# A change to a kernel

A Trainium2 kernel in raw Bass. Each change is traced through the code before it is run; then its result is given, and at the end why.

## The inputs

From the reference program:

~~~python
kernel_name = 'mk_conv_preact_d1_conv_nchw768_a461b6'
_drawn_inputs = setup_inputs
def setup_inputs(seed: int = 0):
    np.random.seed(seed)
    _w = jnp.asarray
    def _rec_inputs():
        import jax
        import jax.numpy as jnp
        _gk = jax.random.key(seed)
        x = -0.0001538 + 1 * jax.random.normal(jax.random.fold_in(_gk, 1), (8, 768, 32, 32), jnp.float32)
        return x
    x = _rec_inputs()
    def _L0_conv_setup():
        import jax, jax.numpy as jnp
        import numpy as np
        HEADS = 12
        key = jax.random.key(seed)
        ks = jax.random.split(key, 5)
        B, C, H, W = (8, 768, 32, 32)
        s = 1.0 / np.sqrt(C)
        x = jax.random.normal(ks[0], (B, C, H, W), dtype=jnp.float32)
        Wq = jax.random.normal(ks[1], (C, C), dtype=jnp.float32) * s
        Wk = jax.random.normal(ks[2], (C, C), dtype=jnp.float32) * s
        Wv = jax.random.normal(ks[3], (C, C), dtype=jnp.float32) * s
        Wp = jax.random.normal(ks[4], (C, C), dtype=jnp.float32) * s
        return {'x': x, 'Wq': Wq, 'Wk': Wk, 'Wv': Wv, 'Wp': Wp}
    _L0_conv_all = _L0_conv_setup()
    _L0_conv_in = {k: v for k, v in _L0_conv_all.items() if k in ('Wq', 'Wk', 'Wv', 'Wp', )}
    del _L0_conv_all
    return {
        "x": x,
        "L0_conv_Wq": _L0_conv_in["Wq"],
        "L0_conv_Wk": _L0_conv_in["Wk"],
        "L0_conv_Wv": _L0_conv_in["Wv"],
        "L0_conv_Wp": _L0_conv_in["Wp"],
    }
def setup_inputs(seed=0):
    import zlib
    import numpy as np
    out = dict(_drawn_inputs(seed))
    spreads = {}
    factors = {}
    for name, (base, spread) in spreads.items():
        noise = np.random.default_rng([zlib.crc32(name.encode()), seed]).standard_normal(out[name].shape)
        drawn = base * np.exp(spread * noise) if base else spread * noise
        out[name] = jnp.asarray(drawn.astype(out[name].dtype))
    for name, factor in factors.items():
        out[name] = (out[name] * factor).astype(out[name].dtype)
    return out
~~~

## The kernel

This version passes the check below. Parts that the changes do not touch are left out, as marked.

~~~python
from contextlib import ExitStack
import concourse.bass as bass
from concourse import mybir
F32 = mybir.dt.float32
F32R = mybir.dt.float32r
I32 = mybir.dt.int32
ALU = mybir.AluOpType
ACT = mybir.ActivationFunctionType
AX = mybir.AxisListType
P = 128
BANK = 512
HEADS = 12
GROUPS = 32
EPS = 1e-5
def f32(ap):
    return ap.bitcast(F32)
class Shapes:
    def __init__(self, x):
        self.B, self.C, self.N = x.shape
        self.KT = self.C // P
        self.DH = self.C // HEADS
        self.HALVES = self.N // BANK
        self.MT = self.N // P
        self.NH = self.B * HEADS
def project_phase(nc, S, x, weights, ident_in, avg_in, wp_dram, q_dram, k_dram, v_dram, psum):
    B, C, N, KT, DH = S.B, S.C, S.N, S.KT, S.DH
    TP = 3
    WG = KT * KT // TP
    VC = C // 2
    VP = VC // P
    NT = BANK // P
    RING = 4
    PER_HALF = 2 * KT + 2 * NT
    NCH = C * N // P // BANK
    assert PER_HALF % RING == 0
    with ExitStack() as ctx:
        def sb(name, shape, dt=F32):
            return ctx.enter_context(nc.sbuf_tensor(name, shape, dt))
        def sem(name):
            return ctx.enter_context(nc.semaphore(name))
# ... lines 41 to 85 left out
        CHAIN = 5 + 3 * 4 + 1
        NEXT_AT = (0, 2)
        STATS_AT, AGGREGATE_AT = 11, 17
        def known(n):
            return isinstance(n, int)
        def wait(eng, s, n):
            if not (known(n) and n <= 0):
                eng.wait_ge(s, n)
        STORES = [sum(2 if g < 2 * KT else 1 for g in range(r, PER_HALF, RING)) for r in range(RING)]
# ... lines 95 to 107 left out
        def _(sp):
            sp.dma_start(ident[:], ident_in).then_inc(const_in, 16)
            sp.dma_start(avg[:], avg_in).then_inc(const_in, 16)
            for w in range(4):
                if w >= 1:
                    sp.wait_ge(w_turned, w * WG)
                sp.dma_start(w_nat, weights[w].rearrange("(o p) c -> p o c", p=P)).then_inc(w_in, 16)
                if w == 1:
                    sp.wait_ge(w_lo_done, WG)
                    for part, src in enumerate((wp_hi, wp_lo)):
                        sp.dma_start(wp_dram[part].rearrange("(k p) o -> p k o", p=P), f32(src)).then_inc(wp_out, 16)
            sp.wait_ge(w_turned, 4 * WG)
            sp.dma_start(x_raw[:], x_v[0]).then_inc(x_in, 16)
            def batch(b, last):
                for half in range(S.HALVES):
                    for g in range(PER_HALF):
                        r = g % RING
                        if half == 0 and g == NEXT_AT[0] + KT and not last:
                            sp.wait_ge(xn_made, (b + 1) * S.HALVES * KT)
                            sp.dma_start(x_raw[:], x_v[bass.ds(b + 1, 1)]).then_inc(x_in, 16)
                        sp.wait_ge(lo_done, (b * S.HALVES + half) * PER_HALF + g + 1)
                        if g < 2 * KT:
                            dst = q_dram if g < KT else k_dram
                            rows = bass.ds(b * C + g % KT * P, P)
                            for part in range(2):
                                sp.dma_start(dst[part, rows, half * BANK:(half + 1) * BANK],
                                             f32(stage[:, r, part * BANK:(part + 1) * BANK])).then_inc(stored[r], 16)
                        else:
                            nt, cg = (g - 2 * KT) // 2, (g - 2 * KT) % 2
                            sp.dma_start(v_dram[bass.ds(b * KT + cg * VP, VP), :, half * NT + nt, :].rearrange("j p d -> p j d"),
                                         f32(stage[:, r, 0:VC]).rearrange("p (j d) -> p j d", j=VP)).then_inc(stored[r], 16)
            all_batches(sp, batch)
            sp.wait_ge(wp_out, 32)
            for r in range(RING):
                sp.wait_ge(stored[r], 16 * STORES[r] * S.HALVES * B)
# ... lines 143 to 197 left out
        def _(act):
            for n in range(4 * WG):
                w, g = n // WG, n % WG
                kt, o0 = g // (KT // TP), g % (KT // TP) * TP
                cols = slice(o0 * P, (o0 + TP) * P)
                act.wait_ge(w_turned, n + 1)
                act.copy((wp_hi if w == 0 else w_hi[:, w - 1])[:, kt, cols], psum[:, n % RING, 0:TP * P]).then_inc(w_hi_done, 1)
            def normalise(unit, half, kt):
                wait(act, xn_lo_done, unit * KT + kt - 1)
                act.activation(xn[:, kt % 2, :], x_raw[:, kt, half * BANK:(half + 1) * BANK], ACT.Identity,
                               bias=shift[:, 0:1], scale=rs[:, 0:1]).then_inc(xn_made, 1)
            act.wait_ge(norm_done, 1)
            for kt in range(KT):
                normalise(0, 0, kt)
            def batch(b, last):
                for half in range(S.HALVES):
                    unit = b * S.HALVES + half
                    for g in range(PER_HALF):
                        r = g % RING
                        if g < 2 * KT:
                            act.wait_ge(group_done, unit * PER_HALF + g + 1)
                            wait(act, stored[r], stored_before(unit, g))
                            act.copy(stage[:, r, 0:BANK], psum[:, r, :]).then_inc(hi_done, 1)
                        kt = prepared(half, g)
                        if kt is not None and not (last and half == 1):
                            if half == 1 and kt == 0:
                                act.wait_ge(norm_done, b + 2)
                            normalise(unit + 1, 1 - half, kt)
            all_batches(act, batch)
        @block.vector
        def _(dve):
# ... lines 229 to 250 left out
            def deviation(b):
                dve.wait_ge(mean_ps, b + 1)
                link(dve.tensor_copy(mean[:], psum[:, RING, 0:1]), b, 2)
                link(dve.tensor_tensor(dev[:], mom[:, 0:1], mean[:], ALU.subtract), b, 3)
                dve.scalar_tensor_tensor(spread[:], dev[:], dev[:, 0:1], mom[:, 1:2], ALU.mult, ALU.add).then_inc(dev_done, 1)
            def inverse_root(b):
                dve.wait_ge(var_ps, b + 1)
                link(dve.tensor_scalar(var[:], psum[:, RING + 1, 0:1], EPS, None, ALU.add), b, 4)
                link(dve.tensor_scalar(yi[:], var[:].bitcast(I32), 1, None, ALU.arith_shift_right), b, 5)
                wait(dve, xn_made, b * S.HALVES * KT)
                link(dve.tensor_scalar(rs[:].bitcast(I32), yi[:], -1.0, float(0x5F3759DF), ALU.mult, ALU.add), b, 6)
                for n in range(4):
                    link(dve.scalar_tensor_tensor(t0[:], rs[:], rs[:, 0:1], var[:], ALU.mult, ALU.mult), b, 7 + 3 * n)
                    link(dve.tensor_scalar(t1[:], t0[:], -0.5, 1.5, ALU.mult, ALU.add), b, 8 + 3 * n)
                    link(dve.tensor_tensor(rs[:], rs[:], t1[:], ALU.mult), b, 9 + 3 * n)
                dve.scalar_tensor_tensor(shift[:], mean[:], -1.0, rs[:], ALU.mult, ALU.mult).then_inc(norm_done, 1)
            def split_x(unit, half, kt):
                n = unit * KT + kt + 1
                if kt == 0:
                    wait(dve, group_done, (unit - 1) * PER_HALF)
                dve.wait_ge(xn_made, n)
                dve.tensor_copy(xn_hi[:, half, kt, :], xn[:, kt % 2, :]).then_inc(xn_hi_done, 1)
                dve.wait_ge(xn_hi_done, n)
                dve.tensor_tensor(xn_lo[:, half, kt, :], xn[:, kt % 2, :], f32(xn_hi[:, half, kt, :]),
                                  ALU.subtract).then_inc(xn_lo_done, 1)
            for c in range(NCH):
                chunk(0, c)
# ... lines 278 to 281 left out
            for kt in range(KT):
                split_x(0, 0, kt)
            def batch(b, last):
                for half in range(S.HALVES):
                    unit = b * S.HALVES + half
                    for g in range(PER_HALF):
                        r = g % RING
                        if g < 2 * KT:
                            dve.wait_ge(hi_done, unit * 2 * KT + g + 1)
                            dve.tensor_tensor(stage[:, r, BANK:2 * BANK], psum[:, r, :], f32(stage[:, r, 0:BANK]),
                                              ALU.subtract).then_inc(lo_done, 1)
                        else:
                            dve.wait_ge(group_done, unit * PER_HALF + g + 1)
                            wait(dve, stored[r], stored_before(unit, g))
                            dve.tensor_copy(f32(stage[:, r, 0:VC]), psum[:, r, 0:VC]).then_inc(lo_done, 1)
                        kt = prepared(half, g)
                        if kt is not None and not (last and half == 1):
# ... lines 299 to 310 left out
                        elif g == 0:
                            inverse_root(b + 1)
            all_batches(dve, batch)
def attend_phase(nc, S, x, wp_dram, q_dram, k_dram, v_dram, o_dram, out, psum):
    B, C, N, KT, DH, MT = S.B, S.C, S.N, S.KT, S.DH, S.MT
    NP = B * KT
    SLOTS = 3
    EXPS = 3
    RING = 3
    BODY = KT
    LAG = KT + 1
    PEELED = 2 * BODY
    SCALE = float(DH) ** -0.5
    OUT_BY_STEP = (5, 4, 5, 4, 5, 4, 5, 4)
    UNITS_BY_STEP = ((1, 1, 0), (1, 1, 0), (0, 0, 1), (1, 1, 1), (1, 1, 0), (1, 1, 1), (1, 1, 0), (1, 0, 0))
    UNITS = 2 * MT
    EARLY = 4
    CHUNKS = 4
    SUMS_AT, UN_AT, SUM_COPY_AT, RECIP_AT, HIGH_AT = 1, 1, 2, 2, 6
    HALF_STEP = MT // 2 - 1
    ADDS = 2 * (MT - 1)
    GROUPS_OF = 2 * KT
    assert sum(OUT_BY_STEP) == 6 * KT and sum(OUT_BY_STEP[:MT // 2]) == 3 * KT
    assert sum(map(sum, UNITS_BY_STEP)) == UNITS and MT == 8 and 2 * DH == P
    assert BODY % SLOTS == 0 and (BODY * MT) % EXPS == 0 and (BODY * MT * 4) % RING == 0
    scores = psum[:, 0:RING, :]
    rows = psum[:, 3:5, :]
    heads = psum[:, 5:7, :]
    small = psum[:, 7, :]
    half_of = (slice(0, DH), slice(DH, P))
    with ExitStack() as ctx:
        def sb(name, shape, dt=F32):
            return ctx.enter_context(nc.sbuf_tensor(name, shape, dt))
        def sem(name):
            return ctx.enter_context(nc.semaphore(name))
        q = sb("q", [P, SLOTS, 2, N], F32R)
        k = sb("k", [P, SLOTS, 2, N], F32R)
        top = sb("top", [P, SLOTS, N], F32R)
        ones_r = sb("ones_r", [P, P], F32R)
        ones = sb("ones", [P, DH])
        v = sb("v", [P, SLOTS, MT, P])
        p_all = sb("p_all", [P, 2, EXPS, N])
        sums = sb("sums", [P, 2, 2, N])
        half_max = sb("half_max", [P, 2, 2, MT])
        neg_max = sb("neg_max", [P, 2, 2, MT], F32R)
        recip = sb("recip", [P, N])
        o = sb("o", [P, N])
        o_hi = sb("o_hi", [P, N], F32R)
        o_lo = sb("o_lo", [P, N], F32R)
# ... lines 360 to 363 left out
        a_last = [(q, k)[kt % 2][:, kt // 2, :, 0:BANK] for kt in range(KT)]
        wp_in = sem("wp_in")
        qk_in = [sem(f"qk_in{s}") for s in range(SLOTS)]
        v_in = [sem(f"v_in{s}") for s in range(SLOTS)]
        set_done = sem("set_done")
        top_in = sem("top_in")
        rows_ready = sem("rows_ready")
        max_done = sem("max_done")
        neg_done = sem("neg_done")
# ... lines 373 to 375 left out
        pv_done = sem("pv_done")
        sums_ready = sem("sums_ready")
        sum_copied = sem("sum_copied")
        recip_done = sem("recip_done")
        un_done = sem("un_done")
        o_done = sem("o_done")
        o_hi_done = sem("o_hi_done")
        o_lo_done = sem("o_lo_done")
        o_out = sem("o_out")
# ... lines 385 to 389 left out
        y_out = [sem(f"y_out{r}") for r in range(2)]
        def known(n):
            return isinstance(n, int)
        def wait(eng, s, n):
            if not (known(n) and n <= 0):
                eng.wait_ge(s, n)
        def all_pairs(eng, pair):
            for p in range(PEELED):
                pair(p, p % BODY, None)
            with eng.Fori(PEELED // BODY, NP // BODY - 1) as u:
                for m in range(BODY):
                    pair(u * BODY + m, m, u)
            for p in range(NP - BODY, NP):
                pair(p, p % BODY, None)
        def at_least(p, n):
            return not known(p) or p >= n
        def before(p, n):
            return not known(p) or p < n
        def turn(p, m, u):
            return p // SLOTS if u is None else u * (BODY // SLOTS) + m // SLOTS
        def after(p, m, u):
            return (p + 1, m + 1, u)
        def units(t):
            done = sum(map(sum, UNITS_BY_STEP[:t]))
            first, second, third = UNITS_BY_STEP[t]
            return (range(done, done + first), range(done + first, done + first + second),
                    range(done + first + second, done + first + second + third))
        SETS = 3
        block = ctx.enter_context(nc.Block())
        @block.sync
        def _(sp):
            def load_qk(p, e, scored):
                wait(sp, s_ready, scored)
                ch = bass.ds(p * P, P)
                sp.dma_start(f32(q[:, e, :, :]), q_dram[:, ch, :].rearrange("s p n -> p s n")).then_inc(qk_in[e], 16)
                sp.dma_start(f32(k[:, e, :, :]), k_dram[:, ch, :].rearrange("s p n -> p s n")).then_inc(qk_in[e], 16)
            def load_v(p, e, before):
                wait(sp, pv_done, before * MT)
                sp.dma_start(v[:, e, :, :], v_dram[bass.ds(p, 1)].rearrange("a p m d -> (a p) m d")).then_inc(v_in[e], 16)
            def maxima(p, m):
                sp.wait_ge(neg_done, p + 1)
                for i in range(2):
                    sp.dma_start(f32(top[i * DH:i * DH + 1, m % SLOTS, :]).rearrange("a (p t) -> a p t", t=MT),
                                 f32(neg_max[:, m % 2, i, :])).then_inc(top_in, 16)
            def where(b, j, s):
                n = 2 * (j - 1) + s
                return (b - 1, n // KT, n % KT) if n >= 0 else (b - 2, 1, n + KT)
            def place(t, b, half, ot):
                return t[bass.ds(b, 1), ot * P:(ot + 1) * P, half * BANK:(half + 1) * BANK].rearrange("a p n -> (a p) n")
            def store_group(p, s, b, half, ot):
                sp.wait_ge(y_done, (p - LAG) * 2 + s + 1)
                sp.dma_start(place(out, b, half, ot), y[:, s, :]).then_inc(y_out[s], 16)
            def load_x(p, s, b, half, ot):
                wait(sp, y_out[s], 16 * (p - LAG))
                sp.dma_start(y[:, s, :], place(x, b, half, ot)).then_inc(x_in[s], 16)
            def load_a(used, b, half, kt, to=a_of, loaded=a_in, stored=None):
                if used is not None:
                    wait(sp, kt_done, used * KT + kt + 1)
                if stored is not None:
                    sp.wait_ge(o_out, stored)
                sp.dma_start(f32(to[kt]), o_dram[:, bass.ds(b * C + kt * P, P), half * BANK:(half + 1) * BANK]
                             .rearrange("s p n -> p s n")).then_inc(loaded[kt], 16)
            def store_head(p):
                ch = bass.ds(p * P, P)
                sp.wait_ge(o_hi_done, p + 1)
                sp.dma_start(o_dram[0, ch, :], f32(o_hi[:])).then_inc(o_out, 16)
                sp.wait_ge(o_lo_done, p + 1)
                sp.dma_start(o_dram[1, ch, :], f32(o_lo[:])).then_inc(o_out, 16)
            def pair(p, m, b):
                j = m % KT
                full = 32 * p if known(p) else sp.snap(32 * p)
                if before(p, NP - 2):
                    load_qk(p + 2, (m + 2) % SLOTS, full)
                if at_least(p, LAG + 1):
                    store_group(p - 1, 1, *where(b, j - 1, 1) if j else where(b - 1, KT - 1, 1))
                if at_least(p, LAG):
                    load_x(p, 1, *where(b, j, 1))
                if before(p, NP - 2):
                    load_v(p + 2, (m + 2) % SLOTS, p)
                if at_least(p, LAG):
                    store_group(p, 0, *where(b, j, 0))
                if at_least(p, LAG - 1):
                    load_x(p + 1, 0, *where(b, j + 1, 0) if j < KT - 1 else where(b + 1, 0, 0))
                begins = j in (0, 3) and at_least(p, LAG - 1)
                source = (b - 1, j // 3)
                used = (p - LAG) * 2 + 1
                if begins:
                    for kt in range(EARLY):
                        load_a(used, *source, kt)
                if not (known(p) and p == NP - 1):
                    maxima(p + 1, m + 1)
                if at_least(p, 1):
                    store_head(p - 1)
                if begins:
                    for kt in range(EARLY, KT):
                        load_a(used, *source, kt, stored=full if kt == EARLY else None)
            load_qk(0, 0, 0)
            load_v(0, 0, 0)
            load_qk(1, 1, 0)
            load_v(1, 1, 0)
            sp.wait_ge(set_done, SETS)
            maxima(0, 0)
            for part in range(2):
                sp.dma_start(f32(wp[:, part, :, :]), wp_dram[part].rearrange("(k p) o -> p k o", p=P)).then_inc(wp_in, 16)
            for p in range(PEELED):
                pair(p, p % BODY, p // KT)
# ... lines 496 to 505 left out
            for s in range(2):
                store_group(NP, s, *where(B, 0, s))
                load_x(NP + 1, s, *where(B, 1, s))
            store_head(NP - 1)
            sp.wait_ge(o_out, NP * 32)
            load_a(None, B - 1, 0, KT - 1, a_last, a_last_in)
            for kt in range(KT):
# ... lines 513 to 519 left out
                sp.wait_ge(y_out[s], 16 * NP)
        @block.gpsimd
        def _(pool):
            def pair(p, m, u):
                for t in range(1, MT):
                    for i in range(2):
                        n = (m * MT + t) % EXPS
                        if t == 1:
                            wait(pool, sums_ready, p - 1)
                        pool.wait_ge(exp_done, (p * MT + t) * 4 + 3 + i)
                        if t > 1:
                            pool.wait_ge(added, p * ADDS + 2 * (t - 2) + i + 1)
                        first = p_all[:, i, (n - 1) % EXPS, :] if t == 1 else sums[:, m % 2, i, :]
                        pool.tensor_tensor(sums[:, m % 2, i, :], first, p_all[:, i, n, :], ALU.add).then_inc(added, 1)
            all_pairs(pool, pair)
        @block.tensor
        def _(pe):
            PRODUCTS = [(kt, wpart, apart) for kt in range(KT) for wpart, apart in ((0, 0), (0, 1), (1, 0))]
            def scores_by_query(p, m, u, unit, to=rows, taken=None):
                t, h = unit // 2, unit % 2
                e = m % SLOTS
                if unit == 0:
                    pe.wait_ge(qk_in[e], 32 * (turn(p, m, u) + 1))
                wait(pe, max_done, (p * UNITS + unit) * 2 if taken is None else taken)
                for i, part in enumerate(half_of):
                    queries = q[part, e, 0, :].rearrange("p (n t) -> p t n", t=MT)[:, t, :]
                    pe.matmul(to[:, i, :], queries, k[part, e, 0, h * BANK:(h + 1) * BANK],
                              start=True, stop=True).then_inc(rows_ready, 1)
            def scores_by_key(p, m, t, h):
                e = m % SLOTS
                if t == 0 and h == 0:
                    pe.wait_ge(top_in, 32 * (p + 1))
                n = (p * MT + t) * 4 + 2 * h
                wait(pe, exp_done, n + 2 - RING)
                cols, keys = slice(h * BANK, (h + 1) * BANK), slice(t * P, (t + 1) * P)
                for c in range(4):
                    for i, part in enumerate(half_of):
                        r = ((m * MT + t) * 4 + 2 * h + i) % RING
                        left, right = ((k[part, e, 0, keys], q[part, e, 0, cols]), (k[part, e, 0, keys], q[part, e, 1, cols]),
                                       (k[part, e, 1, keys], q[part, e, 0, cols]), (ones_r[part, :], top[part, e, cols]))[c]
                        mm = pe.matmul(scores[:, r, :], left, right, start=(c == 0), stop=(c == 3))
                        if c == 3:
                            mm.then_inc(s_ready, 1)
            def values(p, m, u, t):
                e = m % SLOTS
                pe.wait_ge(exp_done, (p * MT + t + 1) * 4)
                if t == 0:
                    wait(pe, un_done, p)
                    pe.wait_ge(v_in[e], 16 * (turn(p, m, u) + 1))
                for h in range(2):
                    cols = slice(h * BANK, (h + 1) * BANK)
                    for i, part in enumerate(half_of):
                        mm = pe.matmul(heads[part, h, :], v[:, e, t, part], p_all[:, i, (m * MT + t) % EXPS, cols],
                                       start=(t == 0), stop=(t == MT - 1))
                mm.then_inc(pv_done, 1)
            def add_up(p, m, taken):
                pe.wait_ge(added, (p + 1) * ADDS)
                pe.wait_ge(max_done, taken)
                for h in range(2):
                    cols = slice(h * BANK, (h + 1) * BANK)
                    for i, part in enumerate(half_of):
                        mm = pe.matmul(rows[part, h, :], ones[:], sums[:, m % 2, i, cols], start=True, stop=True)
                mm.then_inc(sums_ready, 1)
            def output(bank, ot, products, count, of=a_of, loaded=a_in):
                for kt, wpart, apart in products:
                    first = (kt, wpart, apart) == PRODUCTS[0]
                    final = (kt, wpart, apart) == PRODUCTS[-1]
                    if ot == 0 and (wpart, apart) == (0, 0):
                        pe.wait_ge(loaded[kt], 16 * count)
                    mm = pe.matmul(bank, wp[:, wpart, kt, ot * P:(ot + 1) * P], of[kt][:, apart, :], start=first, stop=final)
                    if wpart:
                        mm.then_inc(kt_done, 1)
            for unit in range(UNITS):
                scores_by_query(0, 0, None, unit, to=heads if unit % 2 else rows, taken=2 * (unit - 1))
            pe.wait_ge(set_done, SETS)
            def pair(p, m, u):
                first, last = known(p) and p == 0, known(p) and p == NP - 1
                for t in range(MT):
                    early, middle, late = units(t)
                    scores_by_key(p, m, t, 0)
                    for unit in early if not last else ():
                        scores_by_query(*after(p, m, u), unit)
                    scores_by_key(p, m, t, 1)
                    for unit in middle if not last else ():
                        scores_by_query(*after(p, m, u), unit)
                    for unit in late if not last else ():
                        if t == SUM_COPY_AT:
                            wait(pe, sum_copied, p)
                        scores_by_query(*after(p, m, u), unit)
                    if at_least(p, LAG):
                        s, i = t // (MT // 2), sum(OUT_BY_STEP[:t]) % (3 * KT)
                        n = 2 * (m - LAG) + s
                        if i == 0:
                            wait(pe, y_done, (p - LAG) * 2 + s)
                            if known(p) and p == LAG:
                                pe.wait_ge(wp_in, 32)
                        output(small, n % KT, PRODUCTS[i:i + OUT_BY_STEP[t]],
                               (2 * (p - LAG) + s) // KT + 1 if u is None else u * (2 * BODY // KT) + (n // KT + 1))
                    if t == SUMS_AT and not first:
                        add_up(p - 1, m - 1, ((p + 1) * UNITS + sum(map(sum, UNITS_BY_STEP[:t + 1]))) * 2 if not last else NP * UNITS * 2)
                    if t == 0 and not first:
                        values(p - 1, m - 1, None if u is None else u, MT - 1)
                    if t > 0:
                        values(p, m, u, t - 1)
            all_pairs(pe, pair)
            values(NP - 1, NP - 1, None, MT - 1)
            pe.wait_ge(sum_copied, NP - 1)
            add_up(NP - 1, NP - 1, NP * UNITS * 2)
            for n in range(2 * (NP - LAG), 2 * NP):
                wait(pe, y_done, n - 1 if n > 2 * (NP - LAG) else n)
                bank = psum[:, 7 if n % 2 else 0, :]
                if n // KT == 2 * B - 2:
# ... lines 632 to 635 left out
        def _(act):
            def exponent(p, m, t, h):
                n = p * MT + t
                for i in range(2):
                    r = ((m * MT + t) * 4 + 2 * h + i) % RING
                    if h == 0:
                        back = t - EXPS
                        if i == 0:
                            wait(act, pv_done, n - EXPS + 1)
                        wait(act, added, p * ADDS + (2 * max(back, 1) if back >= 0 else 2 * back + 2) - 1 + i)
                    act.wait_ge(s_ready, n * 4 + 2 * h + i + 1)
                    act.activation(p_all[:, i, (m * MT + t) % EXPS, h * BANK:(h + 1) * BANK], scores[:, r, :], ACT.Exp,
                                   scale=SCALE).then_inc(exp_done, 1)
            def take_heads(p):
                act.wait_ge(pv_done, (p + 1) * MT)
                wait(act, o_lo_done, p)
                act.copy(o[:], heads.rearrange("p a n -> p (a n)")).then_inc(un_done, 1)
            def take_sums(p):
                act.wait_ge(sums_ready, p + 1)
                wait(act, o_done, CHUNKS * p)
                act.copy(recip[:], rows.rearrange("p a n -> p (a n)")).then_inc(sum_copied, 1)
            def high_out(p):
                act.wait_ge(o_done, CHUNKS * (p + 1))
                wait(act, o_out, 32 * p)
                act.copy(o_hi[:], o[:]).then_inc(o_hi_done, 1)
            def pair(p, m, u):
                first = known(p) and p == 0
                for t in range(MT):
                    if t == SUM_COPY_AT and not first:
                        take_sums(p - 1)
                    exponent(p, m, t, 0)
                    if t == UN_AT and not first:
                        take_heads(p - 1)
                    exponent(p, m, t, 1)
                    if t == HIGH_AT and not first:
                        high_out(p - 1)
            all_pairs(act, pair)
            take_heads(NP - 1)
            take_sums(NP - 1)
            high_out(NP - 1)
        @block.vector
        def _(dve):
            def unit_max(p, m, unit, of=rows):
                t, h = unit // 2, unit % 2
                for i in range(2):
                    dve.wait_ge(rows_ready, (p * UNITS + unit) * 2 + i + 1)
                    if unit == 0 and i == 0:
                        wait(dve, neg_done, p)
                    dve.tensor_reduce(half_max[:, h, i, t:t + 1], of[:, i, :], AX.X, ALU.max, negate=True).then_inc(max_done, 1)
            def join(p, m):
                dve.wait_ge(max_done, (p + 1) * UNITS * 2)
                wait(dve, top_in, 32 * (p - 1))
                dve.tensor_tensor(neg_max[:, m % 2, :, :], half_max[:, 0, :, :], half_max[:, 1, :, :], ALU.min).then_inc(neg_done, 1)
            def divide(p, c):
                cols = slice(c * N // CHUNKS, (c + 1) * N // CHUNKS)
                if c == 0:
                    dve.wait_ge(sum_copied, p + 1)
                    dve.wait_ge(un_done, p + 1)
                dve.reciprocal(recip[:, cols], recip[:, cols]).then_inc(recip_done, 1)
                dve.wait_ge(recip_done, CHUNKS * p + c + 1)
                dve.tensor_tensor(o[:, cols], o[:, cols], recip[:, cols], ALU.mult).then_inc(o_done, 1)
            def low_out(p):
                dve.wait_ge(o_hi_done, p + 1)
                wait(dve, o_out, 32 * p)
                dve.tensor_tensor(o_lo[:], o[:], f32(o_hi[:]), ALU.subtract).then_inc(o_lo_done, 1)
            def add_x(n, s, count, bank=small):
                dve.wait_ge(kt_done, (n + 1) * KT)
                dve.wait_ge(x_in[s], 16 * count)
                dve.tensor_tensor(y[:, s, :], bank, y[:, s, :], ALU.add).then_inc(y_done, 1)
            dve.memset(ones[:], 1.0).then_inc(set_done, 1)
            dve.memset(f32(ones_r[:]), 1.0).then_inc(set_done, 1)
            dve.memset(f32(top[:]), 0.0).then_inc(set_done, 1)
            for unit in range(UNITS):
                unit_max(0, 0, unit, heads if unit % 2 else rows)
            join(0, 0)
            def pair(p, m, u):
                first, last = known(p) and p == 0, known(p) and p == NP - 1
                for t in range(MT):
                    early, middle, late = units(t)
                    for unit in early if not last else ():
                        unit_max(p + 1, m + 1, unit)
                    if t == MT - 1 and not last:
                        join(p + 1, m + 1)
                    for unit in middle if not last else ():
                        unit_max(p + 1, m + 1, unit)
                    if RECIP_AT <= t < RECIP_AT + CHUNKS and not first:
                        divide(p - 1, t - RECIP_AT)
                    for unit in late if not last else ():
                        unit_max(p + 1, m + 1, unit)
                    if t in (HALF_STEP, MT - 1) and at_least(p, LAG):
                        s = t // (MT // 2)
                        add_x((p - LAG) * 2 + s, s, p - LAG + 1)
                    if t == HIGH_AT and not first:
                        low_out(p - 1)
            all_pairs(dve, pair)
            for c in range(CHUNKS):
                divide(NP - 1, c)
            for n in range(2 * (NP - LAG), 2 * NP):
                if n == 2 * (NP - LAG) + 2:
                    low_out(NP - 1)
                add_x(n, n % 2, n // 2 + 1, psum[:, 7 if n % 2 else 0, :])
def build(nc, x, wq, wk, wv, wp, ident_in, avg_in, scratch, out):
    S = Shapes(x)
    assert S.C % P == 0 and S.N == 2 * BANK and 2 * S.DH == P and (S.C // GROUPS) % S.KT == 0
    q_dram, k_dram, v_dram, o_dram, wp_dram = scratch
    with nc.psum_tensor("psum", [P, 8, BANK], F32) as psum:
        project_phase(nc, S, x, (wp, wq, wk, wv), ident_in, avg_in, wp_dram, q_dram, k_dram, v_dram, psum)
        attend_phase(nc, S, x, wp_dram, q_dram, k_dram, v_dram, o_dram, out, psum)
def kernel(x, L0_conv_Wq, L0_conv_Wk, L0_conv_Wv, L0_conv_Wp):
    import numpy as np
    import concourse.bacc as bacc
    from concourse.bass_utils import run_bass_kernel_spmd
    nc = bacc.Bacc("TRN2", target_bir_lowering=False, num_devices=1)
    Bn, Cn, Hn, Wn = x.shape
    Nn, Dn = Hn * Wn, Cn // HEADS
# ... lines 751 to 758 left out
    args = [nc.dram_tensor("in_" + n, a.shape, F32, kind="ExternalInput").ap() for n, a in arrays.items()]
    shapes = {
        "q_parts": (2, Bn * Cn, Nn), "k_parts": (2, Bn * Cn, Nn), "v_rows": (Bn * Cn // P, P, Nn // P, 2 * Dn),
        "o_parts": (2, Bn * Cn, Nn), "wp_parts": (2, Cn, Cn),
    }
    scratch = [nc.dram_tensor(n, s, F32, kind="Internal").ap() for n, s in shapes.items()]
    out = nc.dram_tensor("out", (Bn, Cn, Nn), F32, kind="ExternalOutput").ap()
# ... lines 766 to 769 left out
~~~

## The check

Each version is built for the chip and then run in the instruction-level simulator with its race detector on. The run must end, and the outputs must be finite and agree with the reference within bounds. A version can fail by a data race, a semaphore race, a deadlock, NaN or inf, wrong values, a read of memory that it has not written, or a refusal by the build. The simulator fills memory that was never written with NaN and refuses most reads of bytes that still belong to an earlier tile.

## Change 1, to the kernel above

~~~diff
--- before.py
+++ after.py
@@ -311,10 +311,11 @@
                         elif g == 0:
                             inverse_root(b + 1)
             all_batches(dve, batch)
-def attend_phase(nc, S, x, wp_dram, q_dram, k_dram, v_dram, o_dram, out, psum):
+def attend_phase(nc, S, x, wp_dram, q_dram, k_dram, v_dram, o_dram, recip_dram, out, psum):
     B, C, N, KT, DH, MT = S.B, S.C, S.N, S.KT, S.DH, S.MT
     NP = B * KT
     SLOTS = 3
+    V_SLOTS = 2
     EXPS = 3
     RING = 3
     BODY = KT
@@ -322,20 +323,21 @@
     PEELED = 2 * BODY
     SCALE = float(DH) ** -0.5
     OUT_BY_STEP = (5, 4, 5, 4, 5, 4, 5, 4)
-    UNITS_BY_STEP = ((1, 1, 0), (1, 1, 0), (0, 0, 1), (1, 1, 1), (1, 1, 0), (1, 1, 1), (1, 1, 0), (1, 0, 0))
+    UNITS_BY_STEP = ((1, 1, 1),) + ((0, 1, 1),) * 6 + ((0, 1, 0),)
     UNITS = 2 * MT
     EARLY = 4
-    CHUNKS = 4
-    SUMS_AT, UN_AT, SUM_COPY_AT, RECIP_AT, HIGH_AT = 1, 1, 2, 2, 6
+    QUARTER = P // 4
+    SUMS_AT, SUM_COPY_AT, RECIP_AT, DIVIDE_AT, HIGH_AT, LOW_AT = 1, 2, 3, 4, 6, 6
     HALF_STEP = MT // 2 - 1
     ADDS = 2 * (MT - 1)
     GROUPS_OF = 2 * KT
     assert sum(OUT_BY_STEP) == 6 * KT and sum(OUT_BY_STEP[:MT // 2]) == 3 * KT
     assert sum(map(sum, UNITS_BY_STEP)) == UNITS and MT == 8 and 2 * DH == P
-    assert BODY % SLOTS == 0 and (BODY * MT) % EXPS == 0 and (BODY * MT * 4) % RING == 0
+    assert BODY % SLOTS == 0 and BODY % V_SLOTS == 0 and (BODY * MT) % EXPS == 0 and (BODY * MT * 4) % RING == 0
     scores = psum[:, 0:RING, :]
     rows = psum[:, 3:5, :]
     heads = psum[:, 5:7, :]
+    totals = rows[:, 0, :]
     small = psum[:, 7, :]
     half_of = (slice(0, DH), slice(DH, P))
     with ExitStack() as ctx:
@@ -347,13 +349,15 @@
         k = sb("k", [P, SLOTS, 2, N], F32R)
         top = sb("top", [P, SLOTS, N], F32R)
         ones_r = sb("ones_r", [P, P], F32R)
-        ones = sb("ones", [P, DH])
-        v = sb("v", [P, SLOTS, MT, P])
+        ones = sb("ones", [P, QUARTER])
+        v = sb("v", [P, V_SLOTS, MT, P])
         p_all = sb("p_all", [P, 2, EXPS, N])
         sums = sb("sums", [P, 2, 2, N])
-        half_max = sb("half_max", [P, 2, 2, MT])
+        half_max = sb("half_max", [P, 2, MT, 2])
         neg_max = sb("neg_max", [P, 2, 2, MT], F32R)
-        recip = sb("recip", [P, N])
+        total = sb("total", [P, BANK])
+        compact = sb("compact", [P, 2, MT])
+        recip_all = sb("recip_all", [P, N])
         o = sb("o", [P, N])
         o_hi = sb("o_hi", [P, N], F32R)
         o_lo = sb("o_lo", [P, N], F32R)
@@ -364,7 +368,7 @@
         a_last = [(q, k)[kt % 2][:, kt // 2, :, 0:BANK] for kt in range(KT)]
         wp_in = sem("wp_in")
         qk_in = [sem(f"qk_in{s}") for s in range(SLOTS)]
-        v_in = [sem(f"v_in{s}") for s in range(SLOTS)]
+        v_in = [sem(f"v_in{s}") for s in range(V_SLOTS)]
         set_done = sem("set_done")
         top_in = sem("top_in")
         rows_ready = sem("rows_ready")
@@ -376,7 +380,10 @@
         pv_done = sem("pv_done")
         sums_ready = sem("sums_ready")
         sum_copied = sem("sum_copied")
+        compact_in = sem("compact_in")
         recip_done = sem("recip_done")
+        recip_out = sem("recip_out")
+        recip_in = sem("recip_in")
         un_done = sem("un_done")
         o_done = sem("o_done")
         o_hi_done = sem("o_hi_done")
@@ -405,8 +412,8 @@
             return not known(p) or p >= n
         def before(p, n):
             return not known(p) or p < n
-        def turn(p, m, u):
-            return p // SLOTS if u is None else u * (BODY // SLOTS) + m // SLOTS
+        def turn(p, m, u, ring=SLOTS):
+            return p // ring if u is None else u * (BODY // ring) + m // ring
         def after(p, m, u):
             return (p + 1, m + 1, u)
         def units(t):
@@ -431,6 +438,20 @@
                 for i in range(2):
                     sp.dma_start(f32(top[i * DH:i * DH + 1, m % SLOTS, :]).rearrange("a (p t) -> a p t", t=MT),
                                  f32(neg_max[:, m % 2, i, :])).then_inc(top_in, 16)
+            def gather_totals(p):
+                sp.wait_ge(sum_copied, p + 1)
+                for i in range(2):
+                    for h in range(2):
+                        c = 2 * i + h
+                        sp.dma_start(compact[h * DH:(h + 1) * DH, i, :],
+                                     total[c * QUARTER:c * QUARTER + 1, :].rearrange("a (p t) -> a p t", t=MT)).then_inc(compact_in, 16)
+            def spread_recip(p):
+                sp.wait_ge(recip_done, p + 1)
+                wait(sp, o_done, p)
+                sp.dma_start(recip_dram.rearrange("i (p t) -> p i t", t=MT), compact[:]).then_inc(recip_out, 16)
+                sp.wait_ge(recip_out, 16 * (p + 1))
+                for i in range(2):
+                    sp.dma_start(recip_all[half_of[i], :], recip_dram[i:i + 1, :].broadcast_to([DH, N])).then_inc(recip_in, 16)
             def where(b, j, s):
                 n = 2 * (j - 1) + s
                 return (b - 1, n // KT, n % KT) if n >= 0 else (b - 2, 1, n + KT)
@@ -464,8 +485,11 @@
                     store_group(p - 1, 1, *where(b, j - 1, 1) if j else where(b - 1, KT - 1, 1))
                 if at_least(p, LAG):
                     load_x(p, 1, *where(b, j, 1))
-                if before(p, NP - 2):
-                    load_v(p + 2, (m + 2) % SLOTS, p)
+                if not (known(p) and p == NP - 1):
+                    load_v(p + 1, (m + 1) % V_SLOTS, p)
+                if at_least(p, 1):
+                    gather_totals(p - 1)
+                    spread_recip(p - 1)
                 if at_least(p, LAG):
                     store_group(p, 0, *where(b, j, 0))
                 if at_least(p, LAG - 1):
@@ -486,7 +510,6 @@
             load_qk(0, 0, 0)
             load_v(0, 0, 0)
             load_qk(1, 1, 0)
-            load_v(1, 1, 0)
             sp.wait_ge(set_done, SETS)
             maxima(0, 0)
             for part in range(2):
@@ -506,6 +529,8 @@
             for s in range(2):
                 store_group(NP, s, *where(B, 0, s))
                 load_x(NP + 1, s, *where(B, 1, s))
+            gather_totals(NP - 1)
+            spread_recip(NP - 1)
             store_head(NP - 1)
             sp.wait_ge(o_out, NP * 32)
             load_a(None, B - 1, 0, KT - 1, a_last, a_last_in)
@@ -520,6 +545,14 @@
                 sp.wait_ge(y_out[s], 16 * NP)
         @block.gpsimd
         def _(pool):
+            def divide(p):
+                pool.wait_ge(recip_in, 32 * (p + 1))
+                pool.wait_ge(un_done, p + 1)
+                pool.tensor_tensor(o[:], o[:], recip_all[:], ALU.mult).then_inc(o_done, 1)
+            def low_out(p):
+                pool.wait_ge(o_hi_done, p + 1)
+                wait(pool, o_out, 32 * p)
+                pool.tensor_tensor(o_lo[:], o[:], f32(o_hi[:]), ALU.subtract).then_inc(o_lo_done, 1)
             def pair(p, m, u):
                 for t in range(1, MT):
                     for i in range(2):
@@ -531,7 +564,13 @@
                             pool.wait_ge(added, p * ADDS + 2 * (t - 2) + i + 1)
                         first = p_all[:, i, (n - 1) % EXPS, :] if t == 1 else sums[:, m % 2, i, :]
                         pool.tensor_tensor(sums[:, m % 2, i, :], first, p_all[:, i, n, :], ALU.add).then_inc(added, 1)
+                    if t == DIVIDE_AT and at_least(p, 1):
+                        divide(p - 1)
+                    if t == LOW_AT and at_least(p, 1):
+                        low_out(p - 1)
             all_pairs(pool, pair)
+            divide(NP - 1)
+            low_out(NP - 1)
         @block.tensor
         def _(pe):
             PRODUCTS = [(kt, wpart, apart) for kt in range(KT) for wpart, apart in ((0, 0), (0, 1), (1, 0))]
@@ -540,11 +579,11 @@
                 e = m % SLOTS
                 if unit == 0:
                     pe.wait_ge(qk_in[e], 32 * (turn(p, m, u) + 1))
-                wait(pe, max_done, (p * UNITS + unit) * 2 if taken is None else taken)
+                wait(pe, max_done, p * UNITS + unit if taken is None else taken)
                 for i, part in enumerate(half_of):
                     queries = q[part, e, 0, :].rearrange("p (n t) -> p t n", t=MT)[:, t, :]
-                    pe.matmul(to[:, i, :], queries, k[part, e, 0, h * BANK:(h + 1) * BANK],
-                              start=True, stop=True).then_inc(rows_ready, 1)
+                    mm = pe.matmul(to[:, i, :], queries, k[part, e, 0, h * BANK:(h + 1) * BANK], start=True, stop=True)
+                mm.then_inc(rows_ready, 1)
             def scores_by_key(p, m, t, h):
                 e = m % SLOTS
                 if t == 0 and h == 0:
@@ -561,11 +600,11 @@
                         if c == 3:
                             mm.then_inc(s_ready, 1)
             def values(p, m, u, t):
-                e = m % SLOTS
+                e = m % V_SLOTS
                 pe.wait_ge(exp_done, (p * MT + t + 1) * 4)
                 if t == 0:
                     wait(pe, un_done, p)
-                    pe.wait_ge(v_in[e], 16 * (turn(p, m, u) + 1))
+                    pe.wait_ge(v_in[e], 16 * (turn(p, m, u, V_SLOTS) + 1))
                 for h in range(2):
                     cols = slice(h * BANK, (h + 1) * BANK)
                     for i, part in enumerate(half_of):
@@ -575,10 +614,10 @@
             def add_up(p, m, taken):
                 pe.wait_ge(added, (p + 1) * ADDS)
                 pe.wait_ge(max_done, taken)
-                for h in range(2):
-                    cols = slice(h * BANK, (h + 1) * BANK)
-                    for i, part in enumerate(half_of):
-                        mm = pe.matmul(rows[part, h, :], ones[:], sums[:, m % 2, i, cols], start=True, stop=True)
+                for i in range(2):
+                    for h in range(2):
+                        c, cols = 2 * i + h, slice(h * BANK, (h + 1) * BANK)
+                        mm = pe.matmul(totals[c * QUARTER:(c + 1) * QUARTER, :], ones[:], sums[:, m % 2, i, cols], start=True, stop=True)
                 mm.then_inc(sums_ready, 1)
             def output(bank, ot, products, count, of=a_of, loaded=a_in):
                 for kt, wpart, apart in products:
@@ -590,19 +629,18 @@
                     if wpart:
                         mm.then_inc(kt_done, 1)
             for unit in range(UNITS):
-                scores_by_query(0, 0, None, unit, to=heads if unit % 2 else rows, taken=2 * (unit - 1))
+                scores_by_query(0, 0, None, unit, to=heads if unit % 2 else rows, taken=unit - 1)
             pe.wait_ge(set_done, SETS)
             def pair(p, m, u):
                 first, last = known(p) and p == 0, known(p) and p == NP - 1
                 for t in range(MT):
-                    early, middle, late = units(t)
+                    begun, early, late = units(t) if not last else ((), (), ())
+                    for unit in begun:
+                        scores_by_query(*after(p, m, u), unit)
+                    if t == 0 and not first:
+                        values(p - 1, m - 1, None, MT - 1)
                     scores_by_key(p, m, t, 0)
-                    for unit in early if not last else ():
-                        scores_by_query(*after(p, m, u), unit)
-                    scores_by_key(p, m, t, 1)
-                    for unit in middle if not last else ():
-                        scores_by_query(*after(p, m, u), unit)
-                    for unit in late if not last else ():
+                    for unit in early:
                         if t == SUM_COPY_AT:
                             wait(pe, sum_copied, p)
                         scores_by_query(*after(p, m, u), unit)
@@ -615,16 +653,17 @@
                                 pe.wait_ge(wp_in, 32)
                         output(small, n % KT, PRODUCTS[i:i + OUT_BY_STEP[t]],
                                (2 * (p - LAG) + s) // KT + 1 if u is None else u * (2 * BODY // KT) + (n // KT + 1))
-                    if t == SUMS_AT and not first:
-                        add_up(p - 1, m - 1, ((p + 1) * UNITS + sum(map(sum, UNITS_BY_STEP[:t + 1]))) * 2 if not last else NP * UNITS * 2)
-                    if t == 0 and not first:
-                        values(p - 1, m - 1, None if u is None else u, MT - 1)
+                    scores_by_key(p, m, t, 1)
+                    for unit in late:
+                        scores_by_query(*after(p, m, u), unit)
                     if t > 0:
                         values(p, m, u, t - 1)
+                    if t == SUMS_AT and not first:
+                        add_up(p - 1, m - 1, (p + 1) * UNITS + sum(map(sum, UNITS_BY_STEP[:t + 1])) if not last else NP * UNITS)
             all_pairs(pe, pair)
             values(NP - 1, NP - 1, None, MT - 1)
             pe.wait_ge(sum_copied, NP - 1)
-            add_up(NP - 1, NP - 1, NP * UNITS * 2)
+            add_up(NP - 1, NP - 1, NP * UNITS)
             for n in range(2 * (NP - LAG), 2 * NP):
                 wait(pe, y_done, n - 1 if n > 2 * (NP - LAG) else n)
                 bank = psum[:, 7 if n % 2 else 0, :]
@@ -652,10 +691,10 @@
                 act.copy(o[:], heads.rearrange("p a n -> p (a n)")).then_inc(un_done, 1)
             def take_sums(p):
                 act.wait_ge(sums_ready, p + 1)
-                wait(act, o_done, CHUNKS * p)
-                act.copy(recip[:], rows.rearrange("p a n -> p (a n)")).then_inc(sum_copied, 1)
+                wait(act, compact_in, 64 * p)
+                act.copy(total[:], totals).then_inc(sum_copied, 1)
             def high_out(p):
-                act.wait_ge(o_done, CHUNKS * (p + 1))
+                act.wait_ge(o_done, p + 1)
                 wait(act, o_out, 32 * p)
                 act.copy(o_hi[:], o[:]).then_inc(o_hi_done, 1)
             def pair(p, m, u):
@@ -663,12 +702,12 @@
                 for t in range(MT):
                     if t == SUM_COPY_AT and not first:
                         take_sums(p - 1)
+                    if t == 0 and not first:
+                        take_heads(p - 1)
                     exponent(p, m, t, 0)
-                    if t == UN_AT and not first:
-                        take_heads(p - 1)
-                    exponent(p, m, t, 1)
                     if t == HIGH_AT and not first:
                         high_out(p - 1)
+                    exponent(p, m, t, 1)
             all_pairs(act, pair)
             take_heads(NP - 1)
             take_sums(NP - 1)
@@ -677,27 +716,17 @@
         def _(dve):
             def unit_max(p, m, unit, of=rows):
                 t, h = unit // 2, unit % 2
-                for i in range(2):
-                    dve.wait_ge(rows_ready, (p * UNITS + unit) * 2 + i + 1)
-                    if unit == 0 and i == 0:
-                        wait(dve, neg_done, p)
-                    dve.tensor_reduce(half_max[:, h, i, t:t + 1], of[:, i, :], AX.X, ALU.max, negate=True).then_inc(max_done, 1)
+                dve.wait_ge(rows_ready, p * UNITS + unit + 1)
+                if unit == 0:
+                    wait(dve, neg_done, p)
+                dve.tensor_reduce(half_max[:, :, t, h], of, AX.X, ALU.max, negate=True).then_inc(max_done, 1)
             def join(p, m):
-                dve.wait_ge(max_done, (p + 1) * UNITS * 2)
+                dve.wait_ge(max_done, (p + 1) * UNITS)
                 wait(dve, top_in, 32 * (p - 1))
-                dve.tensor_tensor(neg_max[:, m % 2, :, :], half_max[:, 0, :, :], half_max[:, 1, :, :], ALU.min).then_inc(neg_done, 1)
-            def divide(p, c):
-                cols = slice(c * N // CHUNKS, (c + 1) * N // CHUNKS)
-                if c == 0:
-                    dve.wait_ge(sum_copied, p + 1)
-                    dve.wait_ge(un_done, p + 1)
-                dve.reciprocal(recip[:, cols], recip[:, cols]).then_inc(recip_done, 1)
-                dve.wait_ge(recip_done, CHUNKS * p + c + 1)
-                dve.tensor_tensor(o[:, cols], o[:, cols], recip[:, cols], ALU.mult).then_inc(o_done, 1)
-            def low_out(p):
-                dve.wait_ge(o_hi_done, p + 1)
-                wait(dve, o_out, 32 * p)
-                dve.tensor_tensor(o_lo[:], o[:], f32(o_hi[:]), ALU.subtract).then_inc(o_lo_done, 1)
+                dve.tensor_reduce(neg_max[:, m % 2, :, :], half_max[:], AX.X, ALU.min).then_inc(neg_done, 1)
+            def reciprocals(p):
+                dve.wait_ge(compact_in, 64 * (p + 1))
+                dve.reciprocal(compact[:], compact[:]).then_inc(recip_done, 1)
             def add_x(n, s, count, bank=small):
                 dve.wait_ge(kt_done, (n + 1) * KT)
                 dve.wait_ge(x_in[s], 16 * count)
@@ -711,36 +740,29 @@
             def pair(p, m, u):
                 first, last = known(p) and p == 0, known(p) and p == NP - 1
                 for t in range(MT):
-                    early, middle, late = units(t)
-                    for unit in early if not last else ():
+                    begun, early, late = units(t) if not last else ((), (), ())
+                    for unit in (*begun, *early):
                         unit_max(p + 1, m + 1, unit)
                     if t == MT - 1 and not last:
                         join(p + 1, m + 1)
-                    for unit in middle if not last else ():
-                        unit_max(p + 1, m + 1, unit)
-                    if RECIP_AT <= t < RECIP_AT + CHUNKS and not first:
-                        divide(p - 1, t - RECIP_AT)
-                    for unit in late if not last else ():
+                    if t == RECIP_AT and not first:
+                        reciprocals(p - 1)
+                    for unit in late:
                         unit_max(p + 1, m + 1, unit)
                     if t in (HALF_STEP, MT - 1) and at_least(p, LAG):
                         s = t // (MT // 2)
                         add_x((p - LAG) * 2 + s, s, p - LAG + 1)
-                    if t == HIGH_AT and not first:
-                        low_out(p - 1)
             all_pairs(dve, pair)
-            for c in range(CHUNKS):
-                divide(NP - 1, c)
+            reciprocals(NP - 1)
             for n in range(2 * (NP - LAG), 2 * NP):
-                if n == 2 * (NP - LAG) + 2:
-                    low_out(NP - 1)
                 add_x(n, n % 2, n // 2 + 1, psum[:, 7 if n % 2 else 0, :])
 def build(nc, x, wq, wk, wv, wp, ident_in, avg_in, scratch, out):
     S = Shapes(x)
     assert S.C % P == 0 and S.N == 2 * BANK and 2 * S.DH == P and (S.C // GROUPS) % S.KT == 0
-    q_dram, k_dram, v_dram, o_dram, wp_dram = scratch
+    q_dram, k_dram, v_dram, o_dram, wp_dram, recip_dram = scratch
     with nc.psum_tensor("psum", [P, 8, BANK], F32) as psum:
         project_phase(nc, S, x, (wp, wq, wk, wv), ident_in, avg_in, wp_dram, q_dram, k_dram, v_dram, psum)
-        attend_phase(nc, S, x, wp_dram, q_dram, k_dram, v_dram, o_dram, out, psum)
+        attend_phase(nc, S, x, wp_dram, q_dram, k_dram, v_dram, o_dram, recip_dram, out, psum)
 def kernel(x, L0_conv_Wq, L0_conv_Wk, L0_conv_Wv, L0_conv_Wp):
     import numpy as np
     import concourse.bacc as bacc
@@ -759,7 +781,7 @@
     args = [nc.dram_tensor("in_" + n, a.shape, F32, kind="ExternalInput").ap() for n, a in arrays.items()]
     shapes = {
         "q_parts": (2, Bn * Cn, Nn), "k_parts": (2, Bn * Cn, Nn), "v_rows": (Bn * Cn // P, P, Nn // P, 2 * Dn),
-        "o_parts": (2, Bn * Cn, Nn), "wp_parts": (2, Cn, Cn),
+        "o_parts": (2, Bn * Cn, Nn), "wp_parts": (2, Cn, Cn), "recip_rows": (2, Nn),
     }
     scratch = [nc.dram_tensor(n, s, F32, kind="Internal").ap() for n, s in shapes.items()]
     out = nc.dram_tensor("out", (Bn, Cn, Nn), F32, kind="ExternalOutput").ap()
~~~

### Trace

1. Diff in order.
- Constants: `V_SLOTS = 2`; `UNITS_BY_STEP` is now (1,1,1), six of (0,1,1), (0,1,0); `QUARTER` = 32; `CHUNKS` is gone; `totals` is bank 3.
- Buffers: `ones` [128,32], `v` with two slots, `half_max` [P,2,MT,2]; new `total`, `compact` [128,2,8] and `recip_all`; `recip` is gone.
- Semaphores: `v_in` has two entries; new `compact_in`, `recip_out`, `recip_in`. `turn` gains a ring argument.
- SP: `gather_totals` and `spread_recip` are added in `pair` and in the tail; `load_v` runs one pair ahead.
- Pool: `divide` and `low_out` move here from DVE.
- PE: one increment of `rows_ready` per unit, reordered steps, `add_up` into four quadrants of bank 3.
- ACT: `take_sums` copies to `total`; `take_heads` moves to t=0; `high_out` moves before the second exponent.
- DVE: one reduce per unit, `join` by reduce, `reciprocals`, shorter tail.
- `build`/`kernel`: `recip_rows` (2, N) scratch, passed as `recip_dram`.

2. Do the unit counts hold? The new tuple sums to 3 + 12 + 1 = 16 = `UNITS`. Unit n of pair p+1 waits `max_done` at (p+1)*16+n, so every earlier unit has been reduced before banks 3 and 4 are rewritten. In the prologue `taken=unit-1`: unit 2 waits for 1, the reduce of unit 0, which used the same `rows`. Unit 15's read of `heads` precedes `values(0, ..)` through `join`, `maxima(0)` and the wait on `top_in` 32. These counts agree.

3. Is the reduction right? `tensor_reduce(half_max[:, :, t, h], of, AX.X, ..., negate=True)` takes [P,2,512] to [P,2]. `join` reduces the innermost h of [P,2,8,2] by min into [P,2,8], the same value as the old min of two halves. The next unit 0 waits `neg_done` p, so `half_max` is not overwritten early.

4. Is `add_up` legal and ordered? The outputs start at partitions 0, 32, 64 and 96, each 32 wide, in bank 3. The Trainium skill's PSUM page says that a first matmul's clear covers the bank and the quadrants written, so four starts in four quadrants leave each other alone. `add_up(p-1)` at t=1 waits for (p+1)*16+5 reductions, exactly the units issued by then, and the unit at t=2 waits `sum_copied` p before bank 3 is written again. No collision remains there.

5. `v` with two slots: `load_v(p+1, (m+1) % V_SLOTS, p)` waits `pv_done` at 8p, the end of pair p-1, the last user of that slot. For p=0 it fills slot 1 without a wait. `turn(.., V_SLOTS)` gives 3u + m//2 = p//2, since 6u is even. When m=0, `values(p-1, m-1, ..)` picks slot -1 % 2 = 1, the right parity.

6. Data path of the reciprocals. Row c = 2i+h of `total` starts at partition 32c; its 512 values go to `compact[h*64:(h+1)*64, i, :]`. Query h*512 + 8a + t lands at partition h*64+a, column t, and "i (p t) -> p i t" restores that index in DRAM. `recip_all` half i receives row i, matching head i's partitions in `o`. `total` is rewritten only after `compact_in` 64p. `compact` is refilled only after SP waited `recip_out` of the previous turn. `recip_all` and `recip_dram` are rewritten only after `o_done` p, which follows Pool's wait for `recip_in` 32p. The DRAM read follows `sp.wait_ge(recip_out, 16 * (p + 1))`. Every reuse is covered by a printed wait.

7. Can a middle pair, say p=20, hang? PE starts with unit 0 of pair 21, then `values(19, .., 7)`; ACT's `take_heads(19)` needs `pv_done` 160, which that gives, and `o_lo_done` 19, from Pool in pair 19 at t=6. `add_up(19)` at t=1 feeds `take_sums(19)` at t=2. SP reaches `gather_totals(19)` after `load_v(21)` (`pv_done` 160) and after the store of y_done 26 from the previous pair. DVE runs `reciprocals(19)` at t=3, before its `add_x`. SP's next wait on `y_done` in `store_group(20, 0)` comes after `spread_recip(19)`, so the two queues agree here.
Pool's `divide(19)` at t=4 follows the adds of t=4; the exponent at t=7 needs only `added` up to t=4. ACT's `high_out` at t=6 needs that `divide`, and Pool's adds of t=6 need the exponent after `high_out`; no ring closes. The steady state runs.

8. Does the tail keep the same order? With B=8, KT=6, NP=48 and LAG=7, the last full pair is p=47. SP's `pair(47)` calls `gather_totals(46)`, so `compact_in` reaches 64*47 = 3008 from the pairs. The remaining 64 come only from `gather_totals(NP - 1)`, which the diff puts after this loop:
`for s in range(2): store_group(NP, s, ...); load_x(NP + 1, s, ...)`.

`store_group(48, 0)` waits `y_done` >= (48-7)*2+0+1 = 83.

9. Who brings `y_done` to 83? In `pair(47)` DVE calls `add_x` with (47-7)*2+s, n = 80 and 81, so `y_done` is 82 at the end of the pairs. Increment 83 is `add_x(82, ..)`, the first turn of DVE's tail loop `for n in range(2 * (NP - LAG), 2 * NP)`. The diff puts `reciprocals(NP - 1)` ahead of that loop, and it begins with `dve.wait_ge(compact_in, 64 * (p + 1))`, that is 3072.
So DVE stands at 3008 of 3072 and needs SP's `gather_totals(47)`; SP stands at 82 of 83 and needs DVE's `add_x(82)`. Each engine's stream is in order, so neither passes its wait.

10. Could another instruction supply either count? `compact_in` is incremented only in `gather_totals`, and `y_done` only in `add_x`, in all printed code. Some SP tail lines before this loop are left out; the diff adds nothing among them, and `gather_totals` is a new name, so none can call it. The old DVE tail began with `divide(NP - 1, c)`, which waited on ACT's `sum_copied` and `un_done` alone and so never depended on SP; that is what allowed the old SP order. The second turn, `store_group(48, 1)` at 84, would meet the same ring.

11. Weighing. Shapes, banks, slots and steady-state waits close. The ring in the tail between SP's `store_group(NP, 0)` and DVE's `reciprocals(NP - 1)` does not depend on timing, and it prevents the run from ending. An unusual operand form refused by the builder is a smaller possibility. The forecast is a deadlock at the end of the attention phase.

Verdict before the run: it deadlocks (chance of passing: 3 in 100).

### Result

The version deadlocked.

~~~text
DeadlockException: Deadlock detected!
simulate(): machine quiescent with 6 timeline(s) still parked — deadlock:
  Core 0: SP waits for DVE, DVE waits for SP.
  The program has branches, so an instruction said to be still to come may never run.
  Core 0: SP is stuck at I-5858 (DMACopy, kernel.py:462): y_done (Sem164) is 82 and must be >= 83. DVE I-19626 (TensorTensor, kernel.py:733) would add 1, but comes 2 instructions after I-19623, where DVE is stuck; 13 more instructions would add to it.
  Core 0: DVE is stuck at I-19623 (Reciprocal, kernel.py:729): compact_in (Sem140) is 3008 and must be >= 3072. SP I-5866 (DMACopy, kernel.py:446) would add 16, but comes 4 instructions after I-5858, where SP is stuck; 3 more instructions would add to it.
  Core 0: ACT is stuck at I-18267 (EventSemaphore, just before kernel.py:699): o_done (Sem145) is 47 and must be >= 48. PL I-7624 (TensorTensor, kernel.py:551) would add 1, but comes 1 instruction after I-7623, where PL is stuck.
  Core 0: PE is stuck at I-14899 (EventSemaphore, just before kernel.py:628): y_done (Sem164) is 82 and must be >= 83. DVE I-19626 (TensorTensor, kernel.py:733) would add 1, but comes 2 instructions after I-19623, where DVE is stuck; 13 more instructions would add to it.
  Core 0: PL is stuck at I-7623 (EventSemaphore, just before kernel.py:551): recip_in (Sem143) is 1504 and must be >= 1536. SP I-5874 (DMACopy, kernel.py:454) would add 16, but comes 10 instructions after I-5858, where SP is stuck; 1 more instruction would add to it.
~~~

## Trying a fix

Steps 8 to 10 found this: SP's I-5858 is `store_group(48, 0)`, with `y_done` 82 of 83, and DVE's I-19623 is `reciprocals(47)`, with `compact_in` 3008 of 3072. The last reciprocal handoff must precede SP's tail stores; ACT, PE and PL only follow.

~~~diff
--- before.py
+++ after.py
@@ -527,9 +527,9 @@
             for kt in range(KT - 1):
                 load_a(None, B - 1, 0, kt, a_last, a_last_in)
+            gather_totals(NP - 1)
+            spread_recip(NP - 1)
             for s in range(2):
                 store_group(NP, s, *where(B, 0, s))
                 load_x(NP + 1, s, *where(B, 1, s))
-            gather_totals(NP - 1)
-            spread_recip(NP - 1)
             store_head(NP - 1)
             sp.wait_ge(o_out, NP * 32)
~~~

`gather_totals(47)` needs `take_sums(47)`, which PE feeds ahead of its tail outputs; its four transfers bring `compact_in` to 3072. DVE then runs `reciprocals(47)` and can reach `add_x(82)`, while `spread_recip(47)` needs only `recip_done` 48 and `o_done` 47. Neither depends on a tail store. The counts and buffers are unchanged. The remaining risk is a fault in the tail, partly left out, or in values not yet compared. Chance of passing: 88 in 100.

The patched version passed the check.

The pass confirms that no second fault lay behind the ring, in the simulator (the patched version was not run on a chip). The patch cures the fault and keeps the whole change; the two tail stores now stand behind the last reciprocal handoff in SP's queue. "must precede SP's tail stores" is too strong: DVE's `reciprocals(NP - 1)` could instead follow `add_x(83)`. "needs only" omits `recip_out` 768, which `spread_recip(47)` supplies itself.

## Why change 1 failed

The rule comes from the code: a wait clears only if its increment can be issued, and each engine's stream is in order. Before the change, DVE reached `add_x(82)` and `add_x(83)`, the adds that SP's two tail stores wait for, without needing anything that stood behind those stores, so SP could wait there for the adds.

A chip would hang as well: the Trainium skill's page "Debugging Trainium Hangs" lists unsatisfiable semaphore waits as a cause.

The trace in hindsight. The forecast was right, and steps 8 and 9 decided it.

One remark in step 10 is wrong in its detail: "waited on ACT's `sum_copied` and `un_done` alone and so never depended on SP". The old `divide` also waited for DVE's own `recip_done`, and `un_done` rests, through `o_lo_done` and `low_out(46)`, on `o_out` 32*46 = 1472 from SP. Those stores belong to pairs already past, so the old tail still closed no ring.

The patched version keeps the steady-state code that steps 2 to 7 examine, and its pass settles their doubts for the simulator. The tail lines left out were named, and the finding did not need them.

To carry over. When work that one engine finished without waiting on a second engine's tail becomes a round trip through that engine's queue, write out the peeled tail of both queues in order, with the semaphore totals at the end of the loop. Check that the two do not each hold, behind the wait where they stand, the increment that the other waits for, directly or through a third engine, even where the steady state closes.
